# Two-layer vision transformer with paired-image attention and routed experts

A Trainium2 kernel in raw Bass, and a series of changes to it. Each change is traced through the code, then its result is given.

The kernel embeds 16 images into 592 tokens and applies two layers of attention and routed expert blocks. Each engine runs its own instruction stream, and named counting semaphores order them. Attention walks over eight pairs of images with two buffers: GpSimd spreads queries and keys and masks values into `vM`, TensorE computes scores, transposes probabilities and forms outputs, VectorE subtracts the maximum and normalises, and ScalarE applies the exponential and evacuates the transposes. Counts run on from layer 0 to layer 1 through the offset `done`. In layer 1 the activations and weights are quantised, and `keep_warm` matmuls on TensorE fill gaps without feeding any result.

## The inputs

The reference program's inputs, by name, type and shape:

~~~text
x: float32 [16, 3, 96, 96]
cls_tok: float32 [1, 1, 256]
L0_tok_Wp: float32 [768, 256]
L0_tok_bp: float32 [256]
L0_tok_ln1_g: float32 [768]
L0_tok_ln1_b: float32 [768]
L0_tok_ln2_g: float32 [256]
L0_tok_ln2_b: float32 [256]
L0_attn_Wq: float32 [256, 256]
L0_attn_bq: float32 [256]
L0_attn_Wk: float32 [256, 256]
L0_attn_bk: float32 [256]
L0_attn_Wv: float32 [256, 256]
L0_attn_bv: float32 [256]
L0_attn_Wo: float32 [256, 256]
L0_attn_bo: float32 [256]
L0_ffn_centroids: float32 [8, 256]
L0_ffn_ln_g: float32 [8, 256]
L0_ffn_ln_b: float32 [8, 256]
L0_ffn_w1: float32 [8, 1024, 256]
L0_ffn_b1: float32 [8, 1024]
L0_ffn_w2: float32 [8, 256, 1024]
L0_ffn_b2: float32 [8, 256]
L1_attn_w_q: float32 [256, 256]
L1_attn_w_k: float32 [256, 256]
L1_attn_w_v: float32 [256, 256]
L1_attn_w_o: float32 [256, 256]
L1_ffn_router_w: float32 [256, 8]
L1_ffn_router_b: float32 [8]
L1_ffn_w1: float32 [8, 256, 2048]
L1_ffn_w2: float32 [8, 1024, 256]
~~~

## The kernel

This version passes the check below. Parts that the changes do not touch are left out, as marked.

~~~python
from contextlib import ExitStack
import numpy as np
import concourse.bass as bass
from concourse import mybir
P = 128
IMAGES, CHANNELS, SIDE, PATCH = 16, 3, 96, 16
GRID = SIDE // PATCH
SEQ = GRID * GRID + 1
TOKENS = IMAGES * SEQ
TILES = -(-TOKENS // P)
ROWS = TILES * P
D = 256
DC = D // P
PD = PATCH * PATCH * CHANNELS
PC = PD // P
HEADS, HD = 16, 16
PAIRS = IMAGES // 2
PW = 2 * SEQ
HALF = TOKENS // 2
QPAD = 64
EXPERTS, FF = 8, 1024
FC = FF // P
WIN = P
WINDOWS = (TOKENS - EXPERTS) // WIN + EXPERTS
MIN_WINDOWS = -(-TOKENS // WIN)
DUMP = WINDOWS * WIN
SLOTS = DUMP + P
EPS = 1e-5
SCALE = HD ** -0.5
NEG = -1e30
WARM_MATMULS = 16
HALF_EVEN = 12582912.0
# ... lines 33 to 35 left out
ALU = mybir.AluOpType
ACT = mybir.ActivationFunctionType
AX = mybir.AxisListType
def constant_columns():
# ... lines 40 to 51 left out
    tables = {
# ... lines 53 to 56 left out
        "causal": np.tile(causal, (1, 8)),
# ... lines 58 to 82 left out
CONST, CONST_ROWS, CONST_AT = constant_columns()
CONST_FIRST = P + TILES
def vit_tower(nc, xp, cls_ln2b, Wp, ln1, bp, ln2_g, const, const_rows, wa0, ba0, wo0, bo0, cent, w1_0, w2_0, par_0, b2_0,
              wa1, router, router_b, w1_1, w2_1, out):
    with ExitStack() as ctx:
        def sb(name, shape, dt=F32):
            return ctx.enter_context(nc.sbuf_tensor(name, shape, dt))
        def sem(name):
            return ctx.enter_context(nc.semaphore(name))
        slots_in = nc.dram_tensor("slots_in", [SLOTS, D], F32)
        slots_out = nc.dram_tensor("slots_out", [SLOTS, D], F32)
        cst = sb("cst", [P, CONST.shape[1]])
        def table(name, rows=P):
            a, b = CONST_AT[name]
            return cst[0:rows, a:b]
# ... lines 98 to 193 left out
        psum = ctx.enter_context(nc.psum_tensor("psum", [P, 8, 512], F32))
        block = None
        S = {}
        def s(name):
            if name not in S:
                S[name] = sem(name)
            return S[name]
        class Chain:
            def __init__(self, eng, name):
                self.eng, self.sem, self.n, self.base = eng, s(name), 0, 0
            def __call__(self, ins):
                ins.then_inc(self.sem, 1)
                self.n += 1
                self.eng.wait_ge(self.sem, self.base + self.n)
            def post(self, ins):
                ins.then_inc(self.sem, 1)
                self.n += 1
                return self.n
            def until(self, ticket):
                self.eng.wait_ge(self.sem, ticket)
            def loop(self, index, per):
                self.start, self.per = self.n, per
                self.base = index * per
            def again(self, offset):
                self.n = self.start + offset
            def end(self, count):
                self.base, self.n = 0, self.start + count
        for name in ("dve_own", "act_own", "pool_own"):
            s(name)
        def loads(sp):
# ... lines 224 to 230 left out
            for dst, src in ((bp_s, bp), (ln2g_s, ln2_g)):
                sp.dma_start(dst[:], src.rearrange("(a d) -> a d", a=1).to_broadcast([P, D])).then_inc(s("in_rows"), 16)
            sp.dma_start(cls_s[:], cls_ln2b[:]).then_inc(s("in_rows"), 16)
            sp.dma_start(cst[:, CONST_FIRST:], const[:, CONST_FIRST:]).then_inc(s("in_const"), 16)
# ... lines 235 to 237 left out
            sp.dma_start(wo0_s[:], wo0[:]).then_inc(s("in_attn0"), 16)
            sp.dma_start(bo0_s[:], bo0.rearrange("(a d) -> a d", a=1).to_broadcast([P, D])).then_inc(s("in_attn0"), 16)
            sp.dma_start(cent_s[:], cent[:]).then_inc(s("in_moe0"), 16)
            sp.dma_start(wa1_s[:], wa1[:]).then_inc(s("in_attn1"), 16)
            sp.dma_start(router_s[:], router[:]).then_inc(s("in_moe1"), 16)
            sp.dma_start(routerb_s[:], router_b.rearrange("(a d) -> a d", a=1).to_broadcast([P, EXPERTS])).then_inc(s("in_moe1"), 16)
            sp.wait_ge(s("zeros"), 1)
            for slots in (slots_in, slots_out):
                sp.dma_start(slots[:, :].rearrange("(w p) d -> p w d", p=P),
                             zero[:].rearrange("p (o d) -> p o d", o=1).to_broadcast([P, SLOTS // P, D])).then_inc(s("slots_zeroed"), 16)
        ZEROED = 32
        def norm_vector(dve, do, src, dst, eps_done, prepare=None):
# ... lines 250 to 266 left out
        EMBED_STAGES = ([("patch", 0), ("patch", 1), ("patch_norm", 0), ("patch", 2), ("patch_norm", 1), ("patch", 3),
# ... lines 268 to 270 left out
        POWERS_OF = {"patch": 0, "y": 1, "h": 2}
        NORMS = 3 * TILES
        EMBED_POWERS = [stage for stage in EMBED_STAGES if stage[0] in POWERS_OF]
# ... lines 274 to 278 left out
            def mean_of(kind, i):
                return mv3[:, POWERS_OF[kind], i, 0:1]
            def rstd_of(kind, i):
                return rstd3[:, POWERS_OF[kind], i:i + 1]
# ... lines 283 to 290 left out
            def power_done(kind, i):
                dve.wait_ge(s("rstd_ready"), EMBED_POWERS.index((kind, i)) + 1)
# ... lines 293 to 338 left out
        def two_banks(c):
            b = 2 * (c % 2)
            return psum[:, b:b + 2, :].rearrange("p b n -> p (b n)")[:, 0:ROWS]
        def patch_banks(i):
            b = 2 * (i % 2)
            return psum[:, b:b + 2, :].rearrange("p b n -> p (b n)")[:, 0:PD]
        def tile_bank(i):
            return psum[:, i, 0:D]
        def embed_scalar(act, do):
            act.wait_ge(s("in_embed"), 32)
            for c in range(PC):
                nc.scalar.activation(wpg_s[:, c, :], wp_s[:, c, :], ACT.Copy, scale=ln1_s[:, 0, c:c + 1]).then_inc(s("wpg_ready"), 1)
            act.wait_ge(s("in_first"), 16)
            nc.scalar.activation(identb[:], ident, ACT.Copy)
            for i in range(TILES):
# ... lines 354 to 358 left out
                nc.scalar.activation(patchT[:, :, i * P:(i + 1) * P], patch_banks(i).rearrange("p (c n) -> p c n", n=P),
                                     ACT.Copy).then_inc(s("patchT"), 1)
            act.wait_ge(s("in_const"), 32)
            nc.scalar.activation(causal_b[:], table("causal"), ACT.Copy).then_inc(s("identb_ready"), 1)
        def embed_tensor(pe):
            def turn(i):
                pe.wait_ge(s("patch_normed"), i + 1)
                if i >= 2:
                    pe.wait_ge(s("patchT"), i - 1)
                for c in range(PC):
                    last = nc.tensor.transpose(patch_banks(i)[:, c * P:(c + 1) * P], patches[:, i, c * P:(c + 1) * P], ident)
                last.then_inc(s("patchT_ps"), 1)
# ... lines 371 to 380 left out
            def row_constants(i):
                if i >= 2:
                    pe.wait_ge(s("h_made"), i - 1)
                nc.tensor.matmul(psum[:, 6 + i % 2, 0:D], patch_row[:, i * P:(i + 1) * P], cls_s[:],
                                 start=True, stop=True).then_inc(s("cls_ps"), 1)
# ... lines 386 to 410 left out
        def turn_tensor(pe, src, normed, turned):
            for i in range(TILES):
                pe.wait_ge(s("x_normed"), normed * TILES + i + 1)
                for c in range(DC):
                    last = nc.tensor.transpose(psum[:, i, c * P:(c + 1) * P], src[:, i, c * P:(c + 1) * P], ident)
                last.then_inc(s("turned_ps"), 1)
        def turn_scalar(act, dst, turned):
            for i in range(TILES):
                act.wait_ge(s("turned_ps"), turned * TILES + i + 1)
                nc.scalar.activation(dst[:, :, i * P:(i + 1) * P], psum[:, i, 0:DC * P].rearrange("p (c n) -> p c n", n=P),
                                     ACT.Copy).then_inc(s("turned"), 1)
        def bank(b, parts=P):
            return psum[0:parts, b, :]
        def reused(engine, semaphore, count):
            if not (isinstance(count, int) and count <= 0):
                engine.wait_ge(semaphore, count)
        def keep_warm(pe, b, count):
            for _ in range(count):
                nc.tensor.matmul(bank(b)[:, 0:8 * SEQ], identb[:], causal_b[:], start=True, stop=True)
        def attention(layer):
            done = layer * PAIRS
            L = f"_a{layer}"
            src = xT if layer == 0 else xTb
            weights = wa0_s if layer == 0 else wq1_s
            Q, K, V = (0, 1, 4) if layer == 0 else (0, 1, 2)
            halves = range(2)
            values = [("v", V, c, half) for half in halves for c in range(DC)]
            def queries_keys(half):
                groups = (Q, Q + 2, K, K + 2) if layer == 0 else (Q, K)
                return [("qk", g, c, half) for c in range(DC) for g in groups]
            by_key = [("t", p) for p in range(PAIRS)]
            units = values + queries_keys(0) + by_key + queries_keys(1)
            def read_count(upto, kind):
                return sum(unit[0] == kind for unit in units[:upto + 1])
            def unit_psum(n, parts=P):
                return psum[0:parts, n % 8, :]
            def project_tensor(pe):
                for n, unit in enumerate(units):
# ... lines 449 to 451 left out
                    if unit[0] == "t":
                        p = unit[1]
                        pe.wait_ge(s("v_read" + L), DC * (p // (PAIRS // 2) + 1))
                        for j in range(2):
                            for c in range(DC):
# ... lines 457 to 465 left out
            def values_twice(c, half):
                return vT[:, c, half * IMAGES // 2:(half + 1) * IMAGES // 2, :, :]
            def twice(tokens):
                return tokens.rearrange("p (i o k) -> p i o k", o=1, k=SEQ).to_broadcast([P, IMAGES // 2, 2, SEQ])
            def project_vector(dve):
                count = 0
                for n, unit in enumerate(units):
                    if unit[0] == "v" and layer == 1:
                        _, g, c, half = unit
                        dve.wait_ge(s("unit" + L), n + 1)
                        nc.vector.tensor_tensor(values_twice(c, half), twice(unit_psum(n)[:, 0:HALF]),
                                                twice(invT[:, half * HALF:(half + 1) * HALF]), ALU.mult).then_inc(s("v_read" + L), 1)
                    if unit[0] != "qk":
                        continue
                    _, g, c, half = unit
                    dve.wait_ge(s("unit" + L), n + 1)
                    if layer == 0:
                        turn, part = count // 2, count % 2
                        reused(dve, s("rotated"), turn - 1)
                        images = lambda a: a.rearrange("p (i k) -> p i k", k=SEQ)
                        nc.vector.scalar_tensor_tensor(
                            out=images(sc[:, turn % 2, part, :]), in0=images(unit_psum(n)[:, 0:HALF]), scalar=ba0_s[:, g, c:c + 1],
                            in1=table("sin" if part else "cos").rearrange("p (o k) -> p o k", o=1).to_broadcast([P, IMAGES // 2, SEQ]),
                            op0=ALU.add, op1=ALU.mult).then_inc(s("qk_read" + L), 1)
                    else:
                        dst = qr if g == Q else kr
                        nc.vector.tensor_tensor(dst[:, c, half * HALF:(half + 1) * HALF], unit_psum(n)[:, 0:HALF],
                                                invT[:, half * HALF:(half + 1) * HALF], ALU.mult).then_inc(s("qk_read" + L), 1)
                    count += 1
            def project_gpsimd(pool):
                if layer == 0:
                    turn = 0
                    for unit in units:
                        if unit[0] == "qk" and unit[1] in (Q, K):
                            _, g, c, half = unit
                            dst = qr if g == Q else kr
                            pool.wait_ge(s("qk_read" + L), 2 * turn + 2)
                            nc.gpsimd.tensor_tensor(dst[:, c, half * HALF:(half + 1) * HALF], sc[:, turn % 2, 0, :],
                                                    sc[:, turn % 2, 1, :], ALU.add).then_inc(s("rotated"), 1)
                            turn += 1
                            if turn == 2 * DC:
                                first_spreads(pool)
            def first_spreads(pool):
                pool.wait_ge(s("rotated") if layer == 0 else s("qk_read" + L), 2 * DC)
                spread_gpsimd(pool, 0, 0)
                spread_gpsimd(pool, 1, 1)
            def project_scalar(act):
                for n, unit in enumerate(units):
                    if unit[0] == "v" and layer == 0:
                        _, g, c, half = unit
                        act.wait_ge(s("unit" + L), n + 1)
                        nc.scalar.activation(values_twice(c, half), twice(unit_psum(n)[:, 0:HALF]), ACT.Identity,
                                             bias=ba0_s[:, 4, c:c + 1]).then_inc(s("v_read" + L), 1)
                    if unit[0] == "t":
                        p = unit[1]
                        act.wait_ge(s("unit" + L), n + 1)
                        nc.scalar.activation(vD[:, 2 * p:2 * p + 2, :], unit_psum(n, PW).rearrange("p (j d) -> p j d", d=D),
                                             ACT.Copy).then_inc(s("t_read" + L), 1)
            def scores_psum(buf):
                return psum[:, 2 * buf:2 * buf + 2, 0:8 * SEQ]
            def scores_tensor(pe, p, buf):
                pe.wait_ge(s("kM_ready"), done + p + 1)
                if not early(p):
                    pe.wait_ge(s("sc_read"), done + p - 1)
                if layer == 1:
                    keep_warm(pe, 2 * buf, 4)
# ... lines 532 to 542 left out
                last.then_inc(s("sc_ps"), 1)
            def early(p):
                return isinstance(p, int) and p < 2
            def turn_probs_tensor(pe, p, buf):
                pe.wait_ge(s("exp"), done + p + 1)
                if not (isinstance(p, int) and p == 0):
                    pe.wait_ge(s("pT_ready"), done + p)
                for g in range(8):
                    last = nc.tensor.transpose(bank(4 + g // 4, PW)[:, (g % 4) * P:(g % 4 + 1) * P],
                                               prob[:, buf, 2 * g:2 * g + 2, :].rearrange("p a k -> p (a k)"), ident)
                last.then_inc(s("pT_ps"), 1)
            def output_tensor(pe, p, buf):
                pe.wait_ge(s("pT_ready"), done + p + 1)
                pe.wait_ge(s("vM_ready"), done + p + 1)
                dst = bank(6 + buf)
                for g in range(8):
                    r, c, hp = g // 4, (g // 2) % 2, g % 2
                    row = 64 * r + 32 * hp
                    for j in range(2):
                        nc.tensor.matmul(dst[row:row + 32, c * PW + j * SEQ:c * PW + (j + 1) * SEQ],
                                         vM[:, buf, j, c * P + row:c * P + row + 32],
                                         pT[:, buf, g, 64 * j:64 * j + SEQ], start=True, stop=True, tile_position=(0, row))
                    last = nc.tensor.matmul(dst[row:row + 32, (DC + c) * PW:(DC + c + 1) * PW], table("head2", PW)[:, 0:2 * HD],
                                            pT[:, buf, g, :].rearrange("p (j q) -> p j q", j=2)[:, :, 0:SEQ],
                                            start=True, stop=True, tile_position=(0, row))
                last.then_inc(s("o_ps"), 1)
            def tensor(pe):
# ... lines 570 to 573 left out
                if layer == 1:
                    keep_warm(pe, 6, 8)
                scores_tensor(pe, 0, 0)
                scores_tensor(pe, 1, 1)
                if layer == 1:
                    keep_warm(pe, 6, 10)
                turn_probs_tensor(pe, 0, 0)
                with pe.Fori(1, PAIRS // 2) as u:
                    for b in range(2):
                        p = u * 2 + b
                        scores_tensor(pe, p, b)
                        turn_probs_tensor(pe, p - 1, 1 - b)
                        output_tensor(pe, p - 2, b)
                def finish(i):
                    pe.wait_ge(s("o_read"), done + min(PAIRS, -(-(i + 1) * P // PW)))
                    if i == TILES - 1:
                        pe.wait_ge(s("pT_ready"), done + PAIRS)
                    for c in range(DC):
                        if layer == 0:
                            last = nc.tensor.matmul(tile_bank(i), oT[:, c, i * P:(i + 1) * P], wo0_s[:, c, :], start=(c == 0), stop=(c == DC - 1))
                        else:
                            last = nc.tensor.transpose(tile_bank(i)[:, c * P:(c + 1) * P], oT[:, c, i * P:(i + 1) * P], ident)
                    last.then_inc(s("finished" + L), 1)
                pe.wait_ge(s("sc_read"), done + PAIRS - 1)
                finish(0)
                finish(1)
                turn_probs_tensor(pe, PAIRS - 1, 1)
                keep_warm(pe, 3, 6)
                output_tensor(pe, PAIRS - 2, 0)
                finish(2)
                keep_warm(pe, 3, 6)
                output_tensor(pe, PAIRS - 1, 1)
                finish(3)
                finish(4)
            def softmax_vector(dve, p, buf):
                heads = lambda a: a.rearrange("p r (n k) -> p r n k", k=SEQ)
                dve.wait_ge(s("sc_ps"), done + p + 1)
                nc.vector.reduce_max(smax[:, buf], heads(scores_psum(buf)), AX.X).then_inc(s("smax"), 1)
                dve.wait_ge(s("smax"), done + p + 1)
                if not early(p):
                    dve.wait_ge(s("exp"), done + p - 1)
                nc.vector.tensor_tensor(heads(sc[:, buf]), heads(scores_psum(buf)),
                                        smax[:, buf].rearrange("p r (n o) -> p r n o", o=1).to_broadcast([P, 2, 8, SEQ]),
                                        ALU.subtract).then_inc(s("sc_read"), 1)
            def output_vector(dve, p, buf):
                dve.wait_ge(s("o_ps"), done + p + 1)
                nc.vector.reciprocal(srec[:], bank(6 + buf)[:, DC * PW:2 * DC * PW]).then_inc(s("srec"), 1)
                dve.wait_ge(s("srec"), done + p + 1)
                dst = oT[:, :, bass.ds(p * PW, PW)]
                raw = bank(6 + buf)[:, 0:DC * PW].rearrange("p (c n) -> p c n", n=PW)
                rec = srec[:].rearrange("p (c n) -> p c n", n=PW)
                if layer == 0:
                    nc.vector.tensor_tensor(dst, raw, rec, ALU.mult).then_inc(s("o_read"), 1)
                else:
                    nc.vector.scalar_tensor_tensor(out=dst, in0=raw, scalar=wmean[:, 2:3], in1=rec, op0=ALU.mult,
                                                   op1=ALU.mult).then_inc(s("o_read"), 1)
                dve.wait_ge(s("o_read"), done + p + 1)
            def vector(dve, do):
                project_vector(dve)
                if layer == 0:
                    dve.wait_ge(s("rotated"), 4 * DC)
                for p in range(2):
                    softmax_vector(dve, p, p)
                with dve.Fori(1, PAIRS // 2) as u:
                    for b in range(2):
                        p = u * 2 + b
                        softmax_vector(dve, p, b)
                        output_vector(dve, p - 2, b)
                output_vector(dve, PAIRS - 2, 0)
                output_vector(dve, PAIRS - 1, 1)
            def spread_gpsimd(pool, p, buf):
                if not early(p):
                    pool.wait_ge(s("sc_ps"), done + p - 1)
                pair = lambda a: a[:, :, bass.ds(p * PW, PW)].rearrange("p c (j k) -> p c j k", k=SEQ)
                nc.gpsimd.tensor_copy(qW[:, buf, :, :, 0:SEQ], pair(qr))
                for c in range(DC):
                    last = nc.gpsimd.tensor_tensor(
                        kM[:, buf, c, :, :, :],
                        kr[:, c, bass.ds(p * PW, PW)].rearrange("p (j o k) -> p j o k", o=1, k=SEQ).to_broadcast([P, 2, 4, SEQ]),
                        table("head4").rearrange("p (o a u) -> p o a u", o=1, u=1).to_broadcast([P, 2, 4, SEQ]), ALU.mult)
                last.then_inc(s("kM_ready"), 1)
            def mask_values_gpsimd(pool, p, buf):
                if not early(p):
                    pool.wait_ge(s("o_read"), done + p - 1)
                nc.gpsimd.tensor_tensor(vM[:, buf, :, :], vD[:, bass.ds(p * 2, 2), :],
                                        table("head2", PW).rearrange("p (o d) -> p o d", o=1).to_broadcast([PW, 2, D]),
                                        ALU.mult).then_inc(s("vM_ready"), 1)
            def gpsimd(pool):
                project_gpsimd(pool)
                if layer == 1:
                    first_spreads(pool)
                pool.wait_ge(s("rotated") if layer == 0 else s("qk_read" + L), 4 * DC)
                pool.wait_ge(s("t_read" + L), PAIRS)
                mask_values_gpsimd(pool, 0, 0)
                mask_values_gpsimd(pool, 1, 1)
                with pool.Fori(1, PAIRS // 2) as u:
                    for b in range(2):
                        p = u * 2 + b
                        spread_gpsimd(pool, p, b)
                        mask_values_gpsimd(pool, p, b)
            def scalar(act):
                def step(p, buf):
                    act.wait_ge(s("sc_read"), done + p + 1)
                    if not early(p):
                        act.wait_ge(s("pT_ps"), done + p - 1)
                    nc.scalar.activation(prob[:, buf].rearrange("p n k -> p (n k)"), sc[:, buf].rearrange("p r n -> p (r n)"), ACT.Exp,
                                         scale=SCALE if layer == 0 else qk_scale[:, 0:1]).then_inc(s("exp"), 1)
                    act.wait_ge(s("pT_ps"), done + p + 1)
                    if not early(p):
                        act.wait_ge(s("o_ps"), done + p - 1)
                    nc.scalar.activation(pT[:, buf], psum[0:PW, 4:6, :].rearrange("p b (g n) -> p (b g) n", n=P),
                                         ACT.Copy).then_inc(s("pT_ready"), 1)
                project_scalar(act)
                step(0, 0)
                step(1, 1)
                with act.Fori(1, PAIRS // 2) as u:
                    for b in range(2):
                        step(u * 2 + b, b)
            return tensor, vector, gpsimd, scalar
        attn0 = attention(0)
        attn1 = attention(1)
        def moe(layer):
            L = f"_m{layer}"
            F1 = FF * (1 + layer)
            w1, w2 = (w1_0, w2_0) if layer == 0 else (w1_1, w2_1)
            logit_w = cent_s if layer == 0 else router_s
            HC = F1 // P
            def load_count(engine):
                return engine.value_load(winexp_i[0:1, WINDOWS + 1:WINDOWS + 2], min_val=MIN_WINDOWS, max_val=WINDOWS)
            def load_pairs(engine):
                return engine.value_load(winexp_i[0:1, WINDOWS + 2:WINDOWS + 3], min_val=-(-MIN_WINDOWS // 2), max_val=WINDOWS // 2)
            def load_seconds(engine):
                return engine.value_load(winexp_i[0:1, WINDOWS + 3:WINDOWS + 4], min_val=MIN_WINDOWS // 2, max_val=WINDOWS // 2)
            def windows(engine, body, before=None):
                engine.wait_ge(s("table" + L), 1)
                count = load_count(engine)
                pairs = load_pairs(engine)
# ... lines 711 to 719 left out
            def logits_tensor(pe):
# ... lines 721 to 728 left out
                nc.tensor.matmul(bank(5)[:, 0:EXPERTS], table("earlier"), mine[:], start=True, stop=True)
                nc.tensor.matmul(bank(6)[:, 0:EXPERTS], table("ones"), mine[:], start=True, stop=True).then_inc(s("ranks" + L), 1)
                keep_warm(pe, 4, 3 * WARM_MATMULS // 2)
            def route_vector(dve, do):
# ... lines 733 to 752 left out
                do(nc.vector.tensor_tensor(hot[:], hot[:], per_row(table("valid")), ALU.mult))
                nc.vector.reduce_sum(mine[:], hot[:].rearrange("p t e -> p e t"), AX.X).then_inc(s("hot" + L), 1)
                ct = cmp[:].rearrange("p (t e u) -> p t e u", e=EXPERTS, u=TILES)
                for i in range(TILES):
# ... lines 757 to 795 left out
                nc.vector.tensor_tensor(winexp_i[:, WINDOWS + 3:WINDOWS + 4], count,
                                        winexp[:, WINDOWS + 2:WINDOWS + 3], ALU.subtract).then_inc(s("table" + L), 1)
                for i in range(TILES):
                    nc.vector.tensor_scalar(chosen[:, i, :], table("slot"), slot_f[:, i:i + 1], None,
# ... lines 800 to 808 left out
            def route_scalar(act):
                act.wait_ge(s("gate_in" + L), 1)
                if layer == 0:
                    nc.scalar.activation(gate[:], gate[:], ACT.Exp, scale=-1.0).then_inc(s("gate_exp" + L), 1)
                    act.wait_ge(s("rstd_ready"), NORMS + 2)
                    for i in range(TILES):
                        nc.scalar.activation(xd[:, i, :], x[:, i, :], ACT.Copy, scale=rstd[:, i:i + 1]).then_inc(s("inner_normed"), 1)
                else:
                    nc.scalar.activation(lexp[:], lexp[:], ACT.Exp).then_inc(s("gate_exp" + L), 1)
            def dispatch_gpsimd(pool):
# ... lines 819 to 826 left out
                def store(u, b):
                    pool.wait_ge(s(f"z_ready{b}" + L), u + 1)
                    pool.dma_start(slots_out[bass.ds((u * 2 + b) * WIN, WIN), :], zw[:, b, :]).then_inc(s(f"z_stored{b}" + L), 16)
                windows(pool, store)
                pairs, seconds = load_pairs(pool), load_seconds(pool)
                pool.wait_ge(s("z_stored0" + L), pairs * 16)
                pool.wait_ge(s("z_stored1" + L), seconds * 16)
                nc.gpsimd.tensor_tensor(stored[:], table("ones")[0:1, 0:1], table("ones")[0:1, 0:1], ALU.mult).then_inc(s("all_stored"), 1)
                pool.wait_ge(s("all_stored"), layer + 1)
                for i in range(TILES):
                    pool.indirect_dma_start(out=z[:, i, :], out_offset=None, in_=slots_out[:, :],
                                            in_offset=bass.IndirectOffsetOnAxis(ap=slot_i[:, i:i + 1], axis=0)).then_inc(s(f"z_back{i}"), 16)
            def following(u, b):
                return (u, 1) if b == 0 else (u + 1, 0)
            def is_first(u):
                return isinstance(u, int) and u == 0
            def weights_sync(sp):
                def expert_of(u, b):
                    return sp.value_load(winexp_i[0:1, bass.ds(u * 2 + b, 1)], min_val=0, max_val=EXPERTS - 1)
                def load_rows(u, b):
                    if not is_first(u):
                        sp.wait_ge(s(f"xw_used{b}" + L), u)
                        sp.dma_start(xw[:, b, :], slots_in[bass.ds((u * 2 + b) * WIN, WIN), :]).then_inc(s(f"xw_in{b}" + L), 16)
                    if layer == 0:
                        e = expert_of(u, b)
                        if not is_first(u):
                            sp.wait_ge(s(f"xwT_ready{b}" + L), u)
                        sp.dma_start(par_s[:, b, 0:2 * DC], par_0[bass.ds(e, 1), :, 0:2 * DC].rearrange("e p n -> (e p) n")).then_inc(s(f"gain_in{b}" + L), 16)
                def load_w1(u, b, e):
                    if not is_first(u):
                        sp.wait_ge(s("hid_ps" + L), (u * 2 + b - 1) * FC)
                    sp.dma_start(w1_s[:, b, 0:DC * F1], w1[bass.ds(e, 1), :, :].rearrange("e p n -> (e p) n")).then_inc(s(f"w1_in{b}" + L), 16)
                def load_w2(u, b, e):
                    if not is_first(u):
                        sp.wait_ge(s(f"w2_used{b}" + L), u)
                    if layer == 0:
                        sp.dma_start(par_s[:, b, 2 * DC:], par_0[bass.ds(e, 1), :, 2 * DC:].rearrange("e p n -> (e p) n")).then_inc(s(f"b1_in{b}" + L), 16)
                    sp.dma_start(w2_s[:, b, :, :].rearrange("p f n -> p (f n)"), w2[bass.ds(e, 1), :, :].rearrange("e p n -> (e p) n")).then_inc(s(f"w2_in{b}" + L), 16)
                    if layer == 0:
                        if not is_first(u):
                            sp.wait_ge(s(f"z_ready{b}" + L), u)
                        sp.dma_start(b2_s[:, b, :], b2_0[bass.ds(e, 1), :].to_broadcast([P, D])).then_inc(s(f"b2_in{b}" + L), 16)
                def load(u, b):
                    if is_first(u):
# ... lines 871 to 880 left out
            def turned_rows(b):
                return bank(7 * b)[:, 0:DC * P]
# ... lines 883 to 978 left out
        def quant_weights_scalar(act):
            act.wait_ge(s("in_attn1"), 16)
            act.wait_ge(s("pT_ps"), PAIRS)
            for g in range(4):
                if g > 0:
# ... lines 984 to 986 left out
        def weight_scales_vector(dve, do):
            dve.wait_ge(s("wsum_ps"), 1)
            do(nc.vector.tensor_scalar(wmean[:], bank(5)[:, 8:12], 1.0 / (D * D), 1e-5, ALU.mult, ALU.max))
            do(nc.vector.reciprocal(wscale[:], wmean[:]))
            do(nc.vector.tensor_tensor(qk_scale[:], wmean[:, 0:1], wmean[:, 1:2], ALU.mult))
            do(nc.vector.tensor_scalar(qk_scale[:], qk_scale[:], SCALE, None, ALU.mult))
# ... lines 993 to 1000 left out
            for g in range(4):
                nc.vector.tensor_scalar(wq1_s[:, :, g, :], ab[:, :, g, :], -1.0, None, ALU.max).then_inc(s("wq1_ready"), 1)
        def wscaleabs():
            return wide[:, 0:DC * 4 * D]
        def quant_weights_tensor(pe):
            pe.wait_ge(s("wsum_ready"), 4)
            nc.tensor.matmul(bank(5)[:, 8:12], table("ones"), wsum[:], start=True, stop=True).then_inc(s("wsum_ps"), 1)
        def quant_vector(dve, do, tile, tag, power, whole=None):
            if whole is not None:
                do(nc.vector.tensor_tensor(tokstat[:, :, 0], rstd[:], rstd[:], ALU.mult))
                nc.vector.tensor_tensor(stat2[:, :, 1], tokstat[:, :, 0], mv[:, :, 1], ALU.mult).then_inc(s("stat" + tag), 1)
                do.post(nc.vector.tensor_reduce(high[:], whole, AX.X, ALU.max))
                dve.wait_ge(s("img_ps" + tag), 1)
                nc.vector.tensor_scalar(img[:, 1:2], bank(7)[0:IMAGES, 1:2], 1.0 / SEQ, None, ALU.mult).then_inc(s("img" + tag), 1)
                extremes = do.post(nc.vector.tensor_reduce(low[:], whole, AX.X, ALU.min))
            else:
                for i in range(TILES):
                    dve.wait_ge(s("finished_a1"), i + 1)
                    counted = do.post(nc.vector.bn_stats(stats[:, i, 0, :], tile(i)))
                for i in range(TILES):
                    do.until(counted - TILES + 1 + i)
                    last = do.post(nc.vector.bn_aggr(mv[:, i, :], stats[:, i, 0:1, :]))
                do.until(last)
                do(nc.vector.tensor_tensor(stat2[:, :, 1], mv[:, :, 0], mv[:, :, 0], ALU.mult))
                do.post(nc.vector.tensor_tensor(stat2[:, :, 1], stat2[:, :, 1], mv[:, :, 1], ALU.add))
                nc.vector.tensor_copy(stat2[:, :, 0], mv[:, :, 0]).then_inc(s("stat" + tag), 1)
                for i in range(TILES):
                    do.post(nc.vector.tensor_reduce(high[:, i:i + 1], tile(i), AX.X, ALU.max))
                dve.wait_ge(s("img_ps" + tag), 1)
                do(nc.vector.tensor_scalar(img[:, 0:2], bank(7)[0:IMAGES, 0:2], 1.0 / SEQ, None, ALU.mult))
                do(nc.vector.tensor_tensor(img[:, 3:4], img[:, 0:1], img[:, 0:1], ALU.mult))
                nc.vector.tensor_tensor(img[:, 1:2], img[:, 1:2], img[:, 3:4], ALU.subtract).then_inc(s("img" + tag), 1)
                for i in range(TILES):
                    extremes = do.post(nc.vector.tensor_reduce(low[:, i:i + 1], tile(i), AX.X, ALU.min))
            dve.wait_ge(s("tok_ps" + tag), 1)
            of_token = bank(7)[:, 8:8 + 2 * TILES].rearrange("p (t a) -> p t a", a=2)
            nc.vector.tensor_scalar(veps[:], of_token[:, :, 1], 0.0, EPS, ALU.max, ALU.add).then_inc(s("veps_ready"), 1)
            do.until(extremes)
            if whole is None:
                do(nc.vector.tensor_copy(tokstat[:, :, 0], of_token[:, :, 0]))
                do.post(nc.vector.tensor_tensor(high[:], high[:], tokstat[:, :, 0], ALU.subtract))
                do(nc.vector.tensor_tensor(low[:], tokstat[:, :, 0], low[:], ALU.subtract))
            else:
                do(nc.vector.tensor_scalar(low[:], low[:], -1.0, None, ALU.mult))
            do(nc.vector.tensor_tensor(high[:], high[:], low[:], ALU.max))
            dve.wait_ge(s("rstd_ready"), power)
            do(nc.vector.tensor_tensor(amax[:], high[:], rstd[:], ALU.mult))
# ... lines 1048 to 1052 left out
            for i in range(TILES):
                if whole is None:
                    normed = do.post(nc.vector.tensor_scalar(z[:, i, :], tile(i), tokstat[:, i, 0:1], rstd[:, i:i + 1], ALU.subtract, ALU.mult))
                else:
                    normed = do.post(nc.vector.tensor_scalar(z[:, i, :], tile(i), rstd[:, i:i + 1], None, ALU.mult))
            do.until(scaled)
            first = normed - TILES + 1
            for i in range(TILES + 1):
                if i < TILES:
                    do.until(first + i)
                    rounded = do.post(nc.vector.tensor_scalar(z[:, i, :], z[:, i, :], act_s[:, i:i + 1], HALF_EVEN, ALU.mult, ALU.add))
                if i > 0:
                    do.until(rounded - 1 if i < TILES else rounded)
                    nc.vector.tensor_scalar(z[:, i - 1, :], z[:, i - 1, :], HALF_EVEN + 127.0, HALF_EVEN - 128.0,
                                            ALU.min, ALU.max).then_inc(s("rounded" + tag), 1)
        def quant_tensor(pe, tag):
            first = 1 if tag == "_x1" else 0
            if tag == "_x1":
                pe.wait_ge(s("z_back3"), 16)
            keep_warm(pe, 6, 3 * WARM_MATMULS // 2 if tag == "_x1" else 8)
            pe.wait_ge(s("stat" + tag), 1)
            for i in range(TILES):
                last = nc.tensor.matmul(bank(7)[0:IMAGES, first:2], table("of_image")[:, i * IMAGES:(i + 1) * IMAGES], stat2[:, i, first:2],
                                        start=(i == 0), stop=(i == TILES - 1))
            last.then_inc(s("img_ps" + tag), 1)
            keep_warm(pe, 6, 4)
            pe.wait_ge(s("img" + tag), 1)
            for i in range(TILES):
                last = nc.tensor.matmul(bank(7)[:, 8 + 2 * i + first:8 + 2 * i + 2], image_of[:, i * P:(i + 1) * P], img[:, first:2],
                                        start=True, stop=True)
            last.then_inc(s("tok_ps" + tag), 1)
            keep_warm(pe, 6, WARM_MATMULS)
            if tag == "_x1":
                pe.wait_ge(s("spread"), 1)
                for i in range(TILES):
                    last = nc.tensor.transpose(two_banks(0)[:, i * P:(i + 1) * P], spread[:, i, :], ident)
                last.then_inc(s("invT_ps"), 1)
            for i in range(TILES):
                pe.wait_ge(s("xq" + tag), i + 1)
                if i >= 2:
                    pe.wait_ge(s("xqT" + tag), i - 1)
                for c in range(DC):
                    last = nc.tensor.transpose(turned_bf16(i)[:, c * P:(c + 1) * P], xqb[:, i, c * P:(c + 1) * P], identb[:])
                last.then_inc(s("xqT_ps" + tag), 1)
                if tag == "_x1":
                    keep_warm(pe, 4, 2)
        def turned_bf16(i):
            return psum[:, 5 + i % 2, :].bitcast(BF16)[:, 0:DC * P]
        def quant_scalar(act, tag):
            def whole_numbers(i):
                act.wait_ge(s("rounded" + tag), i + 1)
                nc.scalar.activation(xqb[:, i, :], z[:, i, :], ACT.Identity, bias=minus_half_even[:]).then_inc(s("xq" + tag), 1)
            def channel_major(i):
                act.wait_ge(s("xqT_ps" + tag), i + 1)
                nc.scalar.activation(xTb[:, :, i * P:(i + 1) * P], turned_bf16(i).rearrange("p (c n) -> p c n", n=P),
                                     ACT.Copy).then_inc(s("xqT" + tag), 1)
            if tag == "_x1":
                act.wait_ge(s("inverse_x1"), 1)
                nc.scalar.activation(spread[:], inv_s[:].rearrange("p (t o) -> p t o", o=1).to_broadcast([P, TILES, P]),
                                     ACT.Copy).then_inc(s("spread"), 1)
            whole_numbers(0)
            if tag == "_x1":
                act.wait_ge(s("invT_ps"), 1)
                nc.scalar.activation(invT[:], two_banks(0), ACT.Copy).then_inc(s("invT_ready"), 1)
            for i in range(1, TILES):
                whole_numbers(i)
# ... lines 1119 to 1132 left out
        def _(pool):
            powers = [NORMS]
            def power():
                pool.wait_ge(s("veps_ready"), powers[0] + 1)
                nc.gpsimd.tensor_tensor(rstd[:], veps[:], table("minus_half"), ALU.pow).then_inc(s("rstd_ready"), 1)
                powers[0] += 1
            embed_gpsimd(pool)
# ... lines 1140 to 1197 left out
            def add_projection(i):
                dve.wait_ge(s("finished_a0"), i + 1)
                return nc.vector.tensor_tensor(h[:, i, :], tile_bank(i), h[:, i, :], ALU.add)
# ... lines 1201 to 1206 left out
            def add_expert(back):
                def add(i):
                    dve.wait_ge(s(f"z_back{i}"), back)
                    return nc.vector.scalar_tensor_tensor(out=h[:, i, :], in0=z[:, i, :], scalar=gate[:, i:i + 1], in1=h[:, i, :],
                                                          op0=ALU.mult, op1=ALU.add)
                return add
# ... lines 1213 to 1219 left out
            def add_projection1(i):
                dve.wait_ge(s("y_attn1"), i + 1)
                return nc.vector.scalar_tensor_tensor(out=h[:, i, :], in0=tile_bank(i), scalar=rsmall[:, i:i + 1], in1=h[:, i, :],
                                                      op0=ALU.mult, op1=ALU.add)
# ... lines 1224 to 1230 left out
def kernel(**inputs):
# ... lines 1232 to 1234 left out
    def rows(w):
        return w.reshape(w.shape[0] // P, P, *w.shape[1:]).swapaxes(0, 1)
    def col(v):
        return v.reshape(-1, P).T
# ... lines 1239 to 1275 left out
    for name, array in arrays.items():
        array = np.ascontiguousarray(array)
        arrays[name] = array
        args[name] = nc.dram_tensor(name, array.shape, mybir.dt.from_np(array.dtype), kind="ExternalInput").ap()
    out = nc.dram_tensor("out", (TOKENS, D), F32, kind="ExternalOutput").ap()
# ... lines 1281 to 1284 left out
~~~

## The check

Each version is built for the chip and then run in the instruction-level simulator with its race detector on. The run must end, and the outputs must be finite and agree with the reference within bounds. A version can fail by a data race (a PSUM bank conflict among them), a semaphore race, a deadlock, NaN or inf, wrong values, a read of memory that it has not written, or a refusal by the build. The simulator fills memory that was never written with NaN and refuses most reads of bytes that still belong to an earlier tile.

## Change 1, to the kernel above

~~~diff
--- before.py
+++ after.py
@@ -429,6 +429,7 @@
                 nc.tensor.matmul(bank(b)[:, 0:8 * SEQ], identb[:], causal_b[:], start=True, stop=True)
         def attention(layer):
             done = layer * PAIRS
+            read = layer * (PAIRS + 2) + 2
             L = f"_a{layer}"
             src = xT if layer == 0 else xTb
             weights = wa0_s if layer == 0 else wq1_s
@@ -585,7 +586,7 @@
                         turn_probs_tensor(pe, p - 1, 1 - b)
                         output_tensor(pe, p - 2, b)
                 def finish(i):
-                    pe.wait_ge(s("o_read"), done + min(PAIRS, -(-(i + 1) * P // PW)))
+                    pe.wait_ge(s("o_read"), read + min(PAIRS, -(-(i + 1) * P // PW)))
                     if i == TILES - 1:
                         pe.wait_ge(s("pT_ready"), done + PAIRS)
                     for c in range(DC):
@@ -627,13 +628,16 @@
                 else:
                     nc.vector.scalar_tensor_tensor(out=dst, in0=raw, scalar=wmean[:, 2:3], in1=rec, op0=ALU.mult,
                                                    op1=ALU.mult).then_inc(s("o_read"), 1)
-                dve.wait_ge(s("o_read"), done + p + 1)
+                dve.wait_ge(s("o_read"), read + p + 1)
             def vector(dve, do):
                 project_vector(dve)
                 if layer == 0:
                     dve.wait_ge(s("rotated"), 4 * DC)
                 for p in range(2):
                     softmax_vector(dve, p, p)
+                    nc.vector.memset(srec[:, 0:1], 0.0).then_inc(s("o_read"), 1)
+                dve.wait_ge(s("t_read" + L), PAIRS)
+                mask_values(dve, 0, 0)
                 with dve.Fori(1, PAIRS // 2) as u:
                     for b in range(2):
                         p = u * 2 + b
@@ -652,10 +656,9 @@
                         kr[:, c, bass.ds(p * PW, PW)].rearrange("p (j o k) -> p j o k", o=1, k=SEQ).to_broadcast([P, 2, 4, SEQ]),
                         table("head4").rearrange("p (o a u) -> p o a u", o=1, u=1).to_broadcast([P, 2, 4, SEQ]), ALU.mult)
                 last.then_inc(s("kM_ready"), 1)
-            def mask_values_gpsimd(pool, p, buf):
-                if not early(p):
-                    pool.wait_ge(s("o_read"), done + p - 1)
-                nc.gpsimd.tensor_tensor(vM[:, buf, :, :], vD[:, bass.ds(p * 2, 2), :],
+            def mask_values(engine, p, buf):
+                engine.wait_ge(s("o_read"), read + p - 1)
+                engine.tensor_tensor(vM[:, buf, :, :], vD[:, bass.ds(p * 2, 2), :],
                                         table("head2", PW).rearrange("p (o d) -> p o d", o=1).to_broadcast([PW, 2, D]),
                                         ALU.mult).then_inc(s("vM_ready"), 1)
             def gpsimd(pool):
@@ -664,13 +667,12 @@
                     first_spreads(pool)
                 pool.wait_ge(s("rotated") if layer == 0 else s("qk_read" + L), 4 * DC)
                 pool.wait_ge(s("t_read" + L), PAIRS)
-                mask_values_gpsimd(pool, 0, 0)
-                mask_values_gpsimd(pool, 1, 1)
                 with pool.Fori(1, PAIRS // 2) as u:
                     for b in range(2):
                         p = u * 2 + b
                         spread_gpsimd(pool, p, b)
-                        mask_values_gpsimd(pool, p, b)
+                        mask_values(pool, p - 1, 1 - b)
+                mask_values(pool, PAIRS - 1, 1)
             def scalar(act):
                 def step(p, buf):
                     act.wait_ge(s("sc_read"), done + p + 1)
~~~

The change masks pair 0 into `vM` on the vector engine and later pairs on GpSimd one pair later, and adds two `memset` increments per layer to `o_read`, with waits rebased on `read`. Two things are to be checked: whether every `vM_ready` count reached implies that the pair `output_tensor` reads is already masked, and whether both `memset` writes to `srec` are complete before `reciprocal` writes it.

In layer 0 `output_tensor(pe, 0, 0)` passes `pe.wait_ge(s("vM_ready"), done + p + 1)` at 1 and then reads `vM[:, 0]`. VectorE fills that half with `mask_values(dve, 0, 0)`, issued after both `memset` increments and a wait on `t_read`. GpSimd's first mask, `mask_values(pool, p - 1, 1 - b)` at p = 2, fills `vM[:, 1]`. It needs `t_read` at 8, `sc_ps` at 1 and `o_read` at `read` = 2. The two `memset`s alone bring `o_read` to 2, so no line orders GpSimd's mask after VectorE's.

If GpSimd is first, pair 1 moves `vM_ready` from 0 to 1. TensorE's waits before that, `kM_ready` at 3 and `exp` at 2, do not need VectorE's mask either. The matmuls then read a `vM[:, 0]` that pair 0 has not reached.

For `srec`, VectorE waits on `smax` for pair 2 before `reciprocal`. That `reduce_max` is queued behind both `memset`s, and the Trainium skill's page "PSUM — Partial Sum Buffer" calls VectorE's queue strict FIFO. The fault is the semaphore race on `vM_ready`.

Verdict: it fails with a semaphore race.

Result: the version failed with a semaphore race.

~~~text
SemaphoreRace: PE (I-1833) waits for semaphore $164 vM_ready >= 1, which can be met by DVE (I-3551) (incremented it to 1) and also by Pool (I-591) (incremented it to 2): on hardware the wait may pass after either.
~~~

## Change 2, to the kernel above

~~~diff
--- before.py
+++ after.py
@@ -429,6 +429,7 @@
                 nc.tensor.matmul(bank(b)[:, 0:8 * SEQ], identb[:], causal_b[:], start=True, stop=True)
         def attention(layer):
             done = layer * PAIRS
+            read = layer * (PAIRS + 2) + 2
             L = f"_a{layer}"
             src = xT if layer == 0 else xTb
             weights = wa0_s if layer == 0 else wq1_s
@@ -585,7 +586,7 @@
                         turn_probs_tensor(pe, p - 1, 1 - b)
                         output_tensor(pe, p - 2, b)
                 def finish(i):
-                    pe.wait_ge(s("o_read"), done + min(PAIRS, -(-(i + 1) * P // PW)))
+                    pe.wait_ge(s("o_read"), read + min(PAIRS, -(-(i + 1) * P // PW)))
                     if i == TILES - 1:
                         pe.wait_ge(s("pT_ready"), done + PAIRS)
                     for c in range(DC):
@@ -627,13 +628,15 @@
                 else:
                     nc.vector.scalar_tensor_tensor(out=dst, in0=raw, scalar=wmean[:, 2:3], in1=rec, op0=ALU.mult,
                                                    op1=ALU.mult).then_inc(s("o_read"), 1)
-                dve.wait_ge(s("o_read"), done + p + 1)
+                dve.wait_ge(s("o_read"), read + p + 1)
             def vector(dve, do):
                 project_vector(dve)
                 if layer == 0:
                     dve.wait_ge(s("rotated"), 4 * DC)
                 for p in range(2):
                     softmax_vector(dve, p, p)
+                    nc.vector.memset(srec[:, 0:1], 0.0).then_inc(s("o_read"), 1)
+                dve.wait_ge(s("o_read"), read)
                 with dve.Fori(1, PAIRS // 2) as u:
                     for b in range(2):
                         p = u * 2 + b
@@ -652,25 +655,22 @@
                         kr[:, c, bass.ds(p * PW, PW)].rearrange("p (j o k) -> p j o k", o=1, k=SEQ).to_broadcast([P, 2, 4, SEQ]),
                         table("head4").rearrange("p (o a u) -> p o a u", o=1, u=1).to_broadcast([P, 2, 4, SEQ]), ALU.mult)
                 last.then_inc(s("kM_ready"), 1)
-            def mask_values_gpsimd(pool, p, buf):
-                if not early(p):
-                    pool.wait_ge(s("o_read"), done + p - 1)
-                nc.gpsimd.tensor_tensor(vM[:, buf, :, :], vD[:, bass.ds(p * 2, 2), :],
-                                        table("head2", PW).rearrange("p (o d) -> p o d", o=1).to_broadcast([PW, 2, D]),
-                                        ALU.mult).then_inc(s("vM_ready"), 1)
             def gpsimd(pool):
                 project_gpsimd(pool)
                 if layer == 1:
                     first_spreads(pool)
                 pool.wait_ge(s("rotated") if layer == 0 else s("qk_read" + L), 4 * DC)
-                pool.wait_ge(s("t_read" + L), PAIRS)
-                mask_values_gpsimd(pool, 0, 0)
-                mask_values_gpsimd(pool, 1, 1)
                 with pool.Fori(1, PAIRS // 2) as u:
                     for b in range(2):
                         p = u * 2 + b
                         spread_gpsimd(pool, p, b)
-                        mask_values_gpsimd(pool, p, b)
+            def mask_values_scalar(act, p, buf):
+                act.wait_ge(s("o_read"), read + p - 1)
+                of_heads = lambda a, odd: a.rearrange("p j (n a d) -> p (j n) a d", a=2, d=HD)[:, :, odd, :]
+                for odd in range(2):
+                    last = nc.scalar.activation(of_heads(vM[:, buf], odd), of_heads(vD[:, bass.ds(p * 2, 2), :], odd), ACT.Copy,
+                                                scale=table("head2", PW)[:, odd * HD:odd * HD + 1])
+                last.then_inc(s("vM_ready"), 1)
             def scalar(act):
                 def step(p, buf):
                     act.wait_ge(s("sc_read"), done + p + 1)
@@ -683,7 +683,9 @@
                         act.wait_ge(s("o_ps"), done + p - 1)
                     nc.scalar.activation(pT[:, buf], psum[0:PW, 4:6, :].rearrange("p b (g n) -> p (b g) n", n=P),
                                          ACT.Copy).then_inc(s("pT_ready"), 1)
+                    mask_values_scalar(act, p, buf)
                 project_scalar(act)
+                act.wait_ge(s("t_read" + L), PAIRS)
                 step(0, 0)
                 step(1, 1)
                 with act.Fori(1, PAIRS // 2) as u:
~~~

The change moves the masking of `vD` into `vM` from GpSimd to two scaled ScalarE copies inside `step`, and adds two `memset` increments per layer to `o_read`, with waits rebased on `read`. Two things are to be checked: whether the column of `head2` used as `scale` equals the former mask for every head, and whether the `o_read` waits inside `step` can always be met.

`output_tensor` multiplies `pT`, whose 74 rows stack two heads of 37 keys, by 32-column strips of `vM`, and by `table("head2", PW)[:, 0:2 * HD]` for the sums. Numerator and sum belong to one head only if the mask is constant over each 16 columns and repeats every 32. `of_heads` views a pair's 512 columns as 16 groups of 2 by 16, and `odd` picks one half of each group. The scales are columns 0 and 16 of `head2`, so the two copies cover all 512 columns with their own head's column, and scale times input is the former product.

Each layer adds two `memset`s and eight outputs to `o_read`, so `read` is 2 and then 12. Steps 0 and 1 need one and two `memset`s, which VectorE issues before its loop. Step p from 2 on needs `output_vector` of pair p - 2. By then the step has passed `o_ps` at `done + p - 1` and `sc_read` at `done + p + 1`, so that pair's output is computed and VectorE is past `softmax_vector` of p. Every wait can be met, and `vM_ready` rises once per pair.

Verdict: it passes the check.

Result: the version passed the check.

## Change 3, to the kernel above

~~~diff
--- before.py
+++ after.py
@@ -429,6 +429,7 @@
                 nc.tensor.matmul(bank(b)[:, 0:8 * SEQ], identb[:], causal_b[:], start=True, stop=True)
         def attention(layer):
             done = layer * PAIRS
+            read = layer * (PAIRS + 2) + 2
             L = f"_a{layer}"
             src = xT if layer == 0 else xTb
             weights = wa0_s if layer == 0 else wq1_s
@@ -585,7 +586,7 @@
                         turn_probs_tensor(pe, p - 1, 1 - b)
                         output_tensor(pe, p - 2, b)
                 def finish(i):
-                    pe.wait_ge(s("o_read"), done + min(PAIRS, -(-(i + 1) * P // PW)))
+                    pe.wait_ge(s("o_read"), read + min(PAIRS, -(-(i + 1) * P // PW)))
                     if i == TILES - 1:
                         pe.wait_ge(s("pT_ready"), done + PAIRS)
                     for c in range(DC):
@@ -627,13 +628,15 @@
                 else:
                     nc.vector.scalar_tensor_tensor(out=dst, in0=raw, scalar=wmean[:, 2:3], in1=rec, op0=ALU.mult,
                                                    op1=ALU.mult).then_inc(s("o_read"), 1)
-                dve.wait_ge(s("o_read"), done + p + 1)
+                dve.wait_ge(s("o_read"), read + p + 1)
             def vector(dve, do):
                 project_vector(dve)
                 if layer == 0:
                     dve.wait_ge(s("rotated"), 4 * DC)
                 for p in range(2):
                     softmax_vector(dve, p, p)
+                    nc.vector.memset(srec[:, 0:1], 0.0).then_inc(s("o_read"), 1)
+                dve.wait_ge(s("o_read"), read)
                 with dve.Fori(1, PAIRS // 2) as u:
                     for b in range(2):
                         p = u * 2 + b
@@ -653,8 +656,7 @@
                         table("head4").rearrange("p (o a u) -> p o a u", o=1, u=1).to_broadcast([P, 2, 4, SEQ]), ALU.mult)
                 last.then_inc(s("kM_ready"), 1)
             def mask_values_gpsimd(pool, p, buf):
-                if not early(p):
-                    pool.wait_ge(s("o_read"), done + p - 1)
+                pool.wait_ge(s("o_read"), read + p - 1)
                 nc.gpsimd.tensor_tensor(vM[:, buf, :, :], vD[:, bass.ds(p * 2, 2), :],
                                         table("head2", PW).rearrange("p (o d) -> p o d", o=1).to_broadcast([PW, 2, D]),
                                         ALU.mult).then_inc(s("vM_ready"), 1)
@@ -665,12 +667,12 @@
                 pool.wait_ge(s("rotated") if layer == 0 else s("qk_read" + L), 4 * DC)
                 pool.wait_ge(s("t_read" + L), PAIRS)
                 mask_values_gpsimd(pool, 0, 0)
-                mask_values_gpsimd(pool, 1, 1)
                 with pool.Fori(1, PAIRS // 2) as u:
                     for b in range(2):
                         p = u * 2 + b
                         spread_gpsimd(pool, p, b)
-                        mask_values_gpsimd(pool, p, b)
+                        mask_values_gpsimd(pool, p - 1, 1 - b)
+                mask_values_gpsimd(pool, PAIRS - 1, 1)
             def scalar(act):
                 def step(p, buf):
                     act.wait_ge(s("sc_read"), done + p + 1)
~~~

The change delays GpSimd's masking of each pair after the first until after the next pair's spread, and adds two `memset` increments per layer to `o_read`, with waits rebased on `read`. Two things are to be checked: whether every wait on `o_read` counts the `memset` increments in both layers, and whether `vM_ready` reaches each count `output_tensor` needs without a cycle through `sc_ps`.

Per layer `o_read` receives two `memset` increments and eight from `output_vector`, ten in all. `read` is 2 in layer 0 and 12 in layer 1, the count just after the layer's own `memset`s. The printed waits use `read + min(...)` on TensorE, `read + p + 1` and `read` on VectorE, and `read + p - 1` on GpSimd. Masking pair p therefore waits for pair p - 2, the last user of that half of `vM`. Pair 0 of layer 1 waits for 11, above layer 0's 10, so its half is free.

`vM_ready` rises for pair 0 before the loop, for pairs 1 to 6 in trips p = 2 to 7, and for pair 7 after it: eight increments in pair order. In trip p TensorE needs the spread of p and then the mask of p - 2. GpSimd's spread of p needs only the scores of p - 2. The mask of p - 2 needs outputs through p - 4, or only `memset`s for pairs 0 and 1. The last mask needs pair 5, which TensorE issues in trip 7. Each GpSimd wait needs TensorE work only from an earlier trip or from before the loop, so no circle forms through `sc_ps`.

Verdict: it passes the check.

Result: the version passed the check.

## Change 4, on top of change 2

~~~diff
--- before.py
+++ after.py
@@ -660,6 +660,7 @@
                 if layer == 1:
                     first_spreads(pool)
                 pool.wait_ge(s("rotated") if layer == 0 else s("qk_read" + L), 4 * DC)
+                pool.wait_ge(s("t_read" + L), PAIRS)
                 with pool.Fori(1, PAIRS // 2) as u:
                     for b in range(2):
                         p = u * 2 + b
~~~

The change adds a GpSimd wait for `t_read` to reach `PAIRS` before the loop of spreads in `gpsimd`. Two things are to be checked: whether `project_scalar` can bring `t_read` to `PAIRS` without anything GpSimd issues after this wait, and whether the `kM_ready` counts that `scores_tensor` needs for pairs 0 and 1 are reached before it.

In `units` all eight `("t", p)` units precede `queries_keys(1)`. GpSimd reaches the new wait after `rotated` at 8 in layer 0, which needs `qk_read` at 16, or after `qk_read` at 8 in layer 1. Those counts include VectorE's read of the last unit, issued after `dve.wait_ge(s("unit" + L), n + 1)` at 28 or 20. The `unit` count is then past every value that `project_scalar` waits for. Its copies into `vD` carry no other wait and stand before `step(0, 0)`, so ScalarE posts `t_read` once for each of the eight pairs. Nothing GpSimd issues after the wait is needed for that.

`first_spreads` runs inside `project_gpsimd` at `turn == 2 * DC` in layer 0, and directly after `project_gpsimd` in layer 1. Each of its two `spread_gpsimd` calls posts `kM_ready` once, so the semaphore is headed to `done + 2` with no help from instructions behind the new wait. `scores_tensor` of pairs 0 and 1 needs `done + 1` and `done + 2`. Pair 2 needs `done + 3`, which the loop supplies once `t_read` is 8. The added wait can only delay the loop.

Verdict: it passes the check.

Result: the version passed the check.
